# A change to a kernel

A Trainium2 kernel in raw Bass. Each change is traced through the code before it is run; then its result is given, and at the end why.

## The inputs

From the reference program:

~~~python
kernel_name = 'mk_adj_resnorm_d2_adj_r2_c3e8ef'
_drawn_inputs = setup_inputs
def setup_inputs(seed: int=0):
    np.random.seed(seed)
    _w = jnp.asarray
    def _rec_inputs():
        import jax
        import jax.numpy as jnp
        _gk = jax.random.key(seed)
        x = -0.000929 + 1 * jax.random.normal(jax.random.fold_in(_gk, 1), (8192, 128), jnp.float32)
        _a = jax.random.bernoulli(jax.random.fold_in(_gk, 2), 0.000244141, (8192, 8192))
        _a = jnp.logical_or(_a, jnp.swapaxes(_a, -1, -2))
        _a = jnp.logical_or(_a, jnp.eye(8192, dtype=bool))
        _af = _a.astype(jnp.float32)
        _af = _af * jax.random.uniform(jax.random.fold_in(_gk, 3), (8192, 8192), jnp.float32, 0.05, 1)
        adj = _af
        return (x, adj)
    x, adj = _rec_inputs()
    def _L0_gnn_setup():
        import jax, jax.numpy as jnp
        import numpy as np
        OVERFLOW_MARGIN = 1e-08
        N, D, OUT = (4096, 128, 128)
        key = jax.random.key(seed)
        k1, k2, k3 = jax.random.split(key, 3)
        values = jax.random.normal(k1, (N, D), dtype=jnp.float32)
        adjacency = jax.random.uniform(k2, (N, N), dtype=jnp.float32)
        W = jax.random.normal(k3, (D, OUT), dtype=jnp.float32) * 0.05
        b = jnp.zeros((OUT,), dtype=jnp.float32)
        return {'values': values, 'adjacency': adjacency, 'W': W, 'b': b}
    _L0_gnn_all = _L0_gnn_setup()
    _L0_gnn_in = {k: v for k, v in _L0_gnn_all.items() if k in ('W', 'b')}
    del _L0_gnn_all
    def _L1_gnn_setup():
        import jax, jax.numpy as jnp
        import numpy as np
        N = 8192
        C = 128
        F = 128
        key = jax.random.key(seed)
        k1, k2, k3, k4 = jax.random.split(key, 4)
        X = jax.random.normal(k1, (N, C), dtype=jnp.float32)
        adj = jax.random.uniform(k2, (N, N), dtype=jnp.float32)
        W = jax.random.normal(k3, (C, F), dtype=jnp.float32) * 0.05
        b = jax.random.normal(k4, (F,), dtype=jnp.float32) * 0.05
        return {'X': X, 'adj': adj, 'W': W, 'b': b}
    _L1_gnn_all = _L1_gnn_setup()
    _L1_gnn_in = {k: v for k, v in _L1_gnn_all.items() if k in ('W', 'b')}
    del _L1_gnn_all
    return {'x': x, 'adj': adj, 'L0_gnn_W': _L0_gnn_in['W'], 'L0_gnn_b': _L0_gnn_in['b'], 'L1_gnn_W': _L1_gnn_in['W'], 'L1_gnn_b': _L1_gnn_in['b']}
def setup_inputs(seed=0):
    import zlib
    import numpy as np
    out = dict(_drawn_inputs(seed))
    spreads = {'L0_gnn_b': (0.0, 0.1)}
    factors = {}
    for name, (base, spread) in spreads.items():
        noise = np.random.default_rng([zlib.crc32(name.encode()), seed]).standard_normal(out[name].shape)
        drawn = base * np.exp(spread * noise) if base else spread * noise
        out[name] = jnp.asarray(drawn.astype(out[name].dtype))
    for name, factor in factors.items():
        out[name] = (out[name] * factor).astype(out[name].dtype)
    return out
~~~

## The kernel

This version passes the check below. Parts that the changes do not touch are left out, as marked.

~~~python
from contextlib import ExitStack
import concourse.bass as bass
from concourse import mybir
P = 128
N = 8192
T = 512
Q = T // P
NB = N // T
TILE = Q * T
HALF = TILE // 2
HQ = Q // 2
NEAR = [3] * NB
FAR_PARTS = 4
OWN_SLOTS = 3
H_SLOTS, LENT1_SLOTS = 4, 14
SHORT_HELD = (5, 9, 10, 11, 12, 13)
LENT3_SLOTS = 6
RING = 4
MORE = 2
AHEAD = {1: 0, 2: 0, 3: 1}
BANKS = 6
W = P + 1
SPILLED, NAT_AT = 9, 7
NAT_BYTES = 16384
PANEL_TAIL = 4
FOLDED, SCALED, NEAR_EVERY, FLUSH_LAG = 2.0, 4.0, 0.7, 0.6
SPLIT_LAG = 2
PREPARE = 4
TURN_EVERY, TURN1_LAG, FEATURES1_LAG = 2, 3, 1
ROWS3 = [r for k in range(NB // 2) for r in (NB - 1 - k, k)]
ALU = mybir.AluOpType
ACT = mybir.ActivationFunctionType
AX = mybir.AxisListType
F32 = mybir.dt.float32
F32R = mybir.dt.float32r
def held(j):
    return min(j, NEAR[j])
def early(i, j):
    return i + held(j) >= j
def far_width(i):
    return T * len([j for j in range(i, NB) if not early(i, j)])
def far_pieces(i, t):
    width, out = far_width(i), []
    for q in range(Q):
        first, last = max(q * width, t * TILE), min((q + 1) * width, (t + 1) * TILE)
        if first < last:
            out.append((q, t - q * width // TILE, first - t * TILE, last - t * TILE))
    return out
def phase(r):
    near = [(1, r, j) for j in range(r, NB) if early(r, j)]
    far = [(0, r, t) for t in range(far_width(r) // T)]
    panel = [(1, i, r - 1) for i in range(r, NB)] if r else []
    half = len(far) // 2
    row = far[:half] + near + far[half:]
    if not panel:
        return row
    kept = min(PANEL_TAIL, len(panel) - 1)
    middle = panel[:len(panel) - kept]
    spread = sorted([((k + 0.5) / len(row), 1, e) for k, e in enumerate(row)] +
                    [((k + 0.5) / len(middle) if k else 0.3 / len(row), 0, e) for k, e in enumerate(middle)])
    return [e for _, _, e in spread] + panel[len(panel) - kept:]
def up(i):
    return NB - 1 - i
class Plan:
    def __init__(self):
        self.loads, self.row_end, self.phase_start = [], [], []
        for r in range(NB):
            self.phase_start.append(len(self.loads))
            self.loads += phase(r)
            needed = [n for n, (sweep, i, j) in enumerate(self.loads) if i == r]
            self.row_end.append(max(needed))
        self.loads += [(2, i, j) for i in reversed(range(NB - 1)) for j in reversed(range(i + 1, NB))]
        self.loads += [(3, i, j) for i in ROWS3 for j in reversed(range(i + 1))]
        number = {key: n for n, key in enumerate(self.loads)}
        self.takes, self.pe_before, self.degree_at = [], {}, []
        ready = [end + SCALED for end in self.row_end]
        steps = []
        for j in range(NB):
            steps.append((self.row_end[j] + FOLDED, 0, "row", j, j))
            for k in range(held(j) + 1):
                steps.append((ready[j] + NEAR_EVERY * k, 1, "near", j - k, j))
            for i in range(j + 1, NB):
                steps.append((max(number[(1, i, j)] + 0.5, ready[j]), 2, "panel", i, j))
        needs, order = [], []
        reached = 0
        for place, _, kind, i, j in sorted(steps):
            reached = max(reached, place)
            if kind == "row":
                self.pe_before.setdefault(len(self.takes), []).extend([("features0", j), ("degree", j)])
                self.degree_at.append(len(self.takes))
                continue
            needs.append(min(-int(-reached // 1), NB * NB - 1))
            order.append(reached)
            self.takes.append((number[(1, i, j)], i, j, (0,)))
        self.natives = len(self.takes)
        for sweep, i, j in self.loads[NB * NB:]:
            n = number[(sweep, i, j)]
            needs.append(max(n, needs[-1]))
            order.append(max(n, order[-1]))
            self.takes.append((n, i, j, (0, 1) if sweep == 2 and not early(i, j) else (1,)))
        self.end = len(self.takes)
        self.needs = needs
        self.row_takes = {i: [u for u in range(self.natives) if self.takes[u][1] == i] for i in range(NB)}
        self.left_takes = {i: [u for u in self.row_takes[i] if self.takes[u][2] < i] for i in range(NB)}
        for i in range(SPILLED):
            assert max(self.takes[u][2] for u in self.row_takes[i]) < i + NAT_AT
        self.group = []
        first, self.last = {}, {}
        for u, (n, i, j, layers) in enumerate(self.takes):
            of = {}
            for layer in layers:
                if u >= self.natives:
                    kind = "late0" if layer == 0 else ("right1" if j > i else "left1")
                    g = of[layer] = (kind, i)
                    first.setdefault(g, u)
                    self.last[g] = u
            self.group.append(of)
        self.first = first
        feature_needed = {}
        for u, (_, i, j, layers) in enumerate(self.takes):
            if 1 in layers:
                feature_needed.setdefault(j, u)
        self.late_rows = [i for i in reversed(range(NB)) if ("late0", i) in first]
        self.turn0, self.turn1, self.features1 = {}, {}, {}
        before = -TURN_EVERY
        for i in reversed(range(NB)):
            end = self.last[("late0", i)] if i in self.late_rows else self.row_takes[i][-1]
            need = feature_needed[i]
            before = self.turn0[i] = min(max(end + 2, before + TURN_EVERY), need)
            self.turn1[i] = min(before + TURN1_LAG, need)
            self.features1[i] = min(self.turn1[i] + FEATURES1_LAG, need)
        self.empty = {g: u + 1 for g, u in self.last.items()}
        self.turn_out = {}
        for m, i in enumerate(ROWS3):
            g = ("left1", i)
            if m >= 2:
                self.empty[g] = max(self.empty[g], self.turn_out[ROWS3[m - 2]])
            self.turn_out[i] = self.empty[g] + 1
            if m >= 1:
                self.turn_out[i] = max(self.turn_out[i], self.turn_out[ROWS3[m - 1]] + 2)
        for table, kind in ((self.turn0, "turn0"), (self.turn1, "turn1"), (self.features1, "features1")):
            for i in reversed(range(NB)):
                if kind != "turn0" or i in self.late_rows:
                    self.pe_before.setdefault(min(table[i], self.end), []).append((kind, i))
        for i in ROWS3:
            self.pe_before.setdefault(min(self.turn_out[i], self.end), []).append(("turn_out", i))
        self.bank, self.bank_turn = {}, {}
        ends, used = [-1] * BANKS, [0] * BANKS
        for g in sorted(first, key=lambda g: first[g]):
            b = min(range(BANKS), key=lambda b: ends[b])
            assert ends[b] <= first[g], (g, ends)
            self.bank[g], self.bank_turn[g] = b, used[b]
            ends[b] = self.empty[g]
            used[b] += 1
        self.visits_before = [max(v for v in range(2 * self.natives) if v % BANKS == b) + 1 for b in range(BANKS)]
        lo_order = []
        for u, (n, i, j, layers) in enumerate(self.takes):
            key = (order[u] + (FLUSH_LAG if u < self.natives else SPLIT_LAG), 0.3)
            lo_order.append(max(key, lo_order[-1] if lo_order else key))
        self.take_of = {n: u for u, (n, _, _, _) in enumerate(self.takes)}
        last_late0 = max(self.last[g] for g in self.last if g[0] == "late0")
        self.lent_again = last_late0
        holds = [None] * (OWN_SLOTS + LENT1_SLOTS + LENT3_SLOTS)
        self.slot, self.held_before = [], []
        for n, (sweep, i, j) in enumerate(self.loads):
            usable = list(range(OWN_SLOTS))
            if sweep < 2:
                usable += range(OWN_SLOTS, OWN_SLOTS + LENT1_SLOTS)
            if sweep == 3:
                usable += range(OWN_SLOTS + LENT1_SLOTS, OWN_SLOTS + LENT1_SLOTS + LENT3_SLOTS)
            def free_at(s):
                m = holds[s]
                if m is None:
                    return -1 if s < OWN_SLOTS + LENT1_SLOTS else needs[last_late0]
                if m not in self.take_of:
                    return m
                return needs[self.take_of[m]]
            def short(s):
                return s < OWN_SLOTS or s - OWN_SLOTS in SHORT_HELD
            fit = [s for s in usable if free_at(s) < n]
            assert fit, (n, self.loads[n], [free_at(s) for s in usable])
            lasting = sweep == 1 and j >= i
            s = min(fit, key=lambda s: (lasting and short(s), free_at(s), s))
            self.slot.append(s)
            self.held_before.append(holds[s])
            holds[s] = n
        def last_on(slots):
            return max([u for u in range(self.natives) if self.slot[self.takes[u][0]] - OWN_SLOTS in slots])
        self.feature_clear = {}
        for i in range(NB):
            over = [H_SLOTS + (o - NAT_BYTES) // (TILE * 4) for o in (i * T * 4, NB * T * 4 + i * T * 4) if o >= NAT_BYTES]
            self.feature_clear[i] = 2 * last_on(over) + 2 if over else 0
        first_use = {0: 2 * last_on(range(LENT1_SLOTS - 4, LENT1_SLOTS)) + 1, 2: 2 * last_on([0]) + 1,
                     3: 2 * last_late0 + 1}
        self.buffer, self.half_before, where = [], [], {}
        for u, (n, _, _, _) in enumerate(self.takes):
            sweep = self.loads[n][0]
            ring = [(0, b) for b in range(RING)] + ([(sweep, b) for b in range(MORE)] if sweep == 3 or u <= last_late0 else [])
            for half in range(2):
                if u < self.natives:
                    self.buffer.append(None)
                    self.half_before.append(None)
                    continue
                b = min(ring, key=lambda b: where.get(b, first_use[b[0]]))
                self.buffer.append(b)
                self.half_before.append(where.get(b, first_use[b[0]]))
                where[b] = 2 * u + half
        self.landings, seen = [], [0] * len(holds)
        self.summed, self.far_summed, total, far_total = [], [], 0, 0
        for n, (sweep, i, j) in enumerate(self.loads):
            seen[self.slot[n]] += 1
            self.landings.append(seen[self.slot[n]])
            first_of_more = sweep == 1 and j == i < NB - 1
            total += sweep == 1 and j >= i and not first_of_more
            far_total += sweep == 0
            self.summed.append(total + first_of_more)
            self.far_summed.append(far_total)
        inf = float("inf")
        def ahead(k, sub):
            return k + AHEAD[self.loads[self.takes[k][0]][0]] if sub and k < self.end else k
        def hi_key(k, sub):
            k = ahead(k, sub)
            return (order[k], 0.25, k, sub) if k < self.end else (inf, 0, k, sub)
        def lo_key(k, sub):
            k = ahead(k, sub)
            return (*lo_order[k], k, sub) if k < self.end else (inf, 0, k, sub)
        act, dve, pool = [], [], []
        for u in range(self.natives):
            dve.append((lo_key(u, 0), "flush", u))
        for u in range(self.natives, self.end):
            act.append((hi_key(u, 0), "high", u))
            dve.append((lo_key(u, 0), "low", u))
        for n in range(NB * NB):
            sweep, i, j = self.loads[n]
            if sweep == 0:
                act.append(((n, 0, 0, 0), "far", n))
            elif j >= i:
                dve.append(((n, 0, 0, 0), "sum", n))
        self.splits = [j for j in reversed(range(NB)) if any(not early(i, j) for i in range(j))]
        for j in self.splits:
            at = number[(2, max(i for i in range(j) if not early(i, j)), NB - 1)] - 2
            act.append(((at, 0.2, 0, 0), "split_high", j))
            dve.append(((at + SPLIT_LAG, 0.31, 0, 0), "split_low", j))
        for i in range(NB):
            row = self.row_end[i]
            dve.append(((row + 0.6, 0, 0, 0), "fold", i))
            dve.append(((row + FOLDED + 0.1, 0, 0, 0), "take_degree", i))
            pool.append(((self.degree_at[i], 0, 0), "root", i))
            dve.append(((row + SCALED - 0.8, 0, 0, 0), "make_scale", i))
            dve.append(((row + SCALED - 0.8, 1, 0, 0), "features0", i))
            if i < SPILLED:
                pool.append(((self.row_takes[i][-1] + 1, 1, 0), "store_nat", i))
        for g in self.last:
            k = self.empty[g]
            (act if g[0] in ("late0", "right1") else dve).append(
                ((hi_key if g[0] in ("late0", "right1") else lo_key)(k, 1), "empty_" + g[0], g[1]))
            if g[0] == "right1":
                pool.append(((k, 2, 0), "store_right1", g[1]))
        for i in reversed(range(NB)):
            k0, k1, k2 = self.turn0[i], self.turn1[i], self.features1[i]
            split = min(k0 + 1, k1)
            if i in self.late_rows:
                dve.append((lo_key(max(k0 - PREPARE, self.turn0[i + 1] + 1), 2), "prepare", i))
            dve.append((lo_key(k0, 3), "add_x", i))
            pool.append(((split, 4, 0), "rstd_x1", i))
            dve.append((lo_key(split, 5), "make_x1", i))
            act.append((hi_key(k1, 6), "x1_columns", i))
            act.append((hi_key(k2, 7), "features1_high", i))
            dve.append((lo_key(k2, 8), "features1_low", i))
            pool.append(((split, 5, 0), "store_x1", i))
            free = self.turn0[i + 2] if i + 2 < NB else self.degree_at[NB - 1]
            pool.append(((max(k0 - 5, free), 9, up(i)), "load_x", i))
        for m, i in enumerate(ROWS3):
            k = self.turn_out[i]
            dve.append((lo_key(k, 3), "add_x1", i))
            pool.append(((k + 1, 4, 0), "rstd_out", i))
            dve.append((lo_key(k + 1, 5), "make_shift", i))
            act.append((hi_key(k + 2, 5), "make_out", i))
            pool.append(((k + 2, 5, 0), "store_out", i))
            free = self.turn_out[ROWS3[m - 2]] if m >= 2 else self.features1[0]
            pool.append(((max(self.empty[("left1", i)] - 6, free), 9, m), "load_x1", i))
        self.act = [e[1:] for e in sorted(act)]
        self.dve = [e[1:] for e in sorted(dve)]
        self.pool = [e[1:] for e in sorted(pool)]
    def nth(self, engine, kinds):
        return {(kind, i): m for m, (kind, i) in enumerate(e for e in engine if e[0] in kinds)}
def gnn_kernel(
    nc: bass.Bass,
    x_rows: bass.AP,
    x_cols: bass.AP,
    adj_tiles: bass.AP,
    adj_far: bass.AP,
    w0: bass.AP,
    b0: bass.AP,
    w1: bass.AP,
    b1: bass.AP,
    out: bass.AP,
    x1_rows: bass.AP,
    sums_rows: bass.AP,
    nat_rows: bass.AP,
):
    plan = Plan()
    loads, takes, end = plan.loads, plan.takes, plan.end
    SLOTS = OWN_SLOTS + LENT1_SLOTS + LENT3_SLOTS
    with ExitStack() as ctx:
        def sem(name):
            return ctx.enter_context(nc.semaphore(name))
        top = [-(-nc.sbuf_base // 64) * 64]
        def at(offset, name, shape, dtype=F32):
            return nc.alloc_sbuf_tensor_at(name, shape, dtype, offset=offset)
        def take_bytes(nbytes):
            offset = top[0]
            top[0] += -(-nbytes // 64) * 64
            return offset
        def put(name, shape, dtype=F32):
            nbytes = 4
            for d in shape[1:]:
                nbytes *= d
            return at(take_bytes(nbytes), name, shape, dtype)
        feats, feats_w = NB * Q * P * 4, NB * Q * W * 4
        feat0_at, high0_at, feat1_at = take_bytes(feats_w), take_bytes(feats), take_bytes(2 * feats)
        feat0 = at(feat0_at, "feat0", [P, NB * Q, W])
        feat0_low = at(feat0_at, "feat0_low", [P, NB * Q, W], F32R)
        feat_low = [feat0_low[:, :, :P], at(feat1_at, "feat1_low", [P, NB * Q, P], F32R)[:, :, :]]
        feat_high = [at(high0_at, "feat0_high", [P, NB * Q, P], F32R)[:, :, :],
                     at(feat1_at + feats, "feat1_high", [P, NB * Q, P], F32R)[:, :, :]]
        nat_last = at(feat1_at, "nat_last", [P, (NB - SPILLED) * Q, W])
        ring_at = take_bytes(2 * RING * HALF * 4)
        high_ring = {0: at(ring_at, "high0", [P, RING, HALF], F32R)}
        low_ring = {0: at(ring_at + RING * HALF * 4, "low0", [P, RING, HALF], F32R)}
        own = put("own", [P, OWN_SLOTS, TILE])
        lent1_h = at(high0_at, "lent1_h", [P, H_SLOTS, TILE])
        lent1 = at(feat1_at + NAT_BYTES, "lent1", [P, LENT1_SLOTS - H_SLOTS, TILE])
        lent3 = at(feat0_at, "lent3", [P, LENT3_SLOTS, TILE])
        offset = feat0_at + LENT3_SLOTS * TILE * 4
        high_ring[2] = at(high0_at, "high2", [P, MORE, HALF], F32R)
        low_ring[2] = at(feat0_at, "low2", [P, MORE, HALF], F32R)
        high_ring[3] = at(offset, "high3", [P, MORE, HALF], F32R)
        low_ring[3] = at(offset + MORE * HALF * 4, "low3", [P, MORE, HALF], F32R)
        stage_at_byte = take_bytes(2 * T * 4)
        stage = at(stage_at_byte, "stage", [P, 2, T])
        o = at(stage_at_byte, "o", [P, 2, Q, P])
        scratch = take_bytes(8 * T * 4 + 64)
        run = at(scratch, "run", [P, TILE])
        rowsum = at(scratch + 16 * T, "rowsum", [P, T])
        x_t = at(scratch + 20 * T, "x_t", [P, 2, T])
        biased = at(scratch + 28 * T, "biased", [P, Q, P])
        x_in = at(scratch, "x_in", [P, 2, Q, P])
        nat_in = at(scratch + 8 * T, "nat_in", [P, 2, Q, W])
        sums_in = at(scratch + 8 * T, "sums_in", [P, 2, T])
        rest = scratch + 16 * T + 64
        h = at(rest, "h", [P, Q, P])
        x1 = at(rest + 4 * T, "x1", [P, Q, P])
# ... lines 354 to 376 left out
        def raw(n):
            s = plan.slot[n]
            if s < OWN_SLOTS:
                return own[:, s, :]
            s -= OWN_SLOTS
            if s < LENT1_SLOTS:
                return lent1_h[:, s, :] if s < H_SLOTS else lent1[:, s - H_SLOTS, :]
            return lent3[:, s - LENT1_SLOTS, :]
        def nat(i):
            if i < SPILLED:
                return feat0[:, (i + NAT_AT) * Q:(i + NAT_AT + 1) * Q, :]
            return nat_last[:, (i - SPILLED) * Q:(i - SPILLED + 1) * Q, :]
        def high(m):
            ring, b = plan.buffer[m]
            return high_ring[ring][:, b, :]
        def low(m):
            ring, b = plan.buffer[m]
            return low_ring[ring][:, b, :]
        acc = [ctx.enter_context(nc.psum_tensor(f"acc{b}", [P, T], F32)) for b in range(BANKS)]
        turned = ctx.enter_context(nc.psum_tensor("turned", [P, T], F32))
        mixed = ctx.enter_context(nc.psum_tensor("mixed", [P, T], F32))
# ... lines 398 to 449 left out
        stage_at = plan.nth(plan.act, ("empty_right1",))
        late = {i: m for m, i in enumerate(plan.late_rows)}
        third = {i: m for m, i in enumerate(ROWS3)}
        def ring_of_x(i):
            r = up(i) % 2
            loaded = sum(16 * (2 if k < SPILLED else 1) for k in range(i, NB) if up(k) % 2 == r)
            return r, loaded
        def ring_of_x1(i):
            r = third[i] % 2
            before = ring_of_x(0 if up(0) % 2 == r else 1)[1]
            loaded = sum(16 * (2 if k != NB - 1 else 1) for k in ROWS3[:third[i] + 1] if third[k] % 2 == r)
            return r, before + loaded
        block = ctx.enter_context(nc.Block())
        @block.sync
        def _(sp):
            sp.dma_start(w_sb[:, :], w0).then_inc(const_landed, 16)
            sp.dma_start(b_sb[:, :], b0.partition_broadcast(P)).then_inc(const_landed, 16)
            for n, (sweep, i, j) in enumerate(loads):
                if n in plan.phase_start:
                    k = plan.phase_start.index(n)
                    if k >= 2:
                        sp.wait_ge(mixed0_done, k - 1)
                    sp.dma_start(x_t[:, k % 2, :], x_cols[:, k * T:(k + 1) * T]).then_inc(x_t_landed[k % 2], 16)
                m = plan.held_before[n]
                if m is not None:
                    if loads[m][0] == 0:
                        sp.wait_ge(far_summed, plan.far_summed[m])
# ... lines 477 to 480 left out
                    else:
                        sp.wait_ge(low_ready, 2 * (plan.take_of[m] - plan.natives) + 2)
                elif plan.slot[n] >= OWN_SLOTS + LENT1_SLOTS:
                    sp.wait_ge(halves_used, 2 * plan.lent_again + 2)
                source = adj_far[plan.far_summed[n] - 1] if sweep == 0 else adj_tiles[i, j]
                sp.dma_start(raw(n), source).then_inc(tile_landed[plan.slot[n]], 16)
        @block.gpsimd
# ... lines 488 to 497 left out
            def stored(i):
                m = stage_at[("empty_right1", i)]
                pool.wait_ge(sums_stored[m % 2], 16 * (m // 2 + 1))
# ... lines 501 to 552 left out
        def _(pe):
            for u in range(end + 1):
# ... lines 555 to 607 left out
                if u == end:
                    break
                n, i, j, layers = takes[u]
                if u < plan.natives:
                    pe.wait_ge(feat0_ready, j + 1)
                    pe.wait_ge(tile_landed[plan.slot[n]], 16 * plan.landings[n])
# ... lines 614 to 624 left out
                    continue
                for layer in layers:
                    g = plan.group[u][layer]
                    if u == plan.first[g]:
# ... lines 629 to 632 left out
                    if layer == 0:
                        pe.wait_ge(split_ready, plan.splits.index(j) + 1)
                    else:
                        pe.wait_ge(feat1_ready, up(j) + 1)
                for half in range(2):
                    a_high, a_low = high(2 * u + half), low(2 * u + half)
                    pe.wait_ge(low_ready, 2 * (u - plan.natives) + half + 1)
                    if half == 1 and u == plan.last.get(("left1", i)):
                        bank = acc[plan.bank[("left1", i)]]
                        for q in range(Q):
                            for f in (feat_high[1], feat_low[1]):
                                nc.tensor.matmul(bank[:, q * P:(q + 1) * P], f[:, i * Q + q, :], ident_r[:, :],
                                                 start=False, stop=False,
                                                 skip_group_check=True)
                    for layer in layers:
                        g = plan.group[u][layer]
                        for c in range(HQ):
# ... lines 650 to 652 left out
                            bank = acc[plan.bank[g]][:, :]
                            nc.tensor.matmul(bank, f_high, a_high[:, chunk], start=(u == plan.first[g] and q == 0), stop=False)
                            nc.tensor.matmul(bank, f_high, a_low[:, chunk], start=False, stop=False)
                            mm = nc.tensor.matmul(bank, f_low, a_high[:, chunk], start=False,
                                                  stop=(u == plan.last[g] and q == Q - 1))
                    mm.then_inc(halves_used, 1)
        @block.scalar
        def _(act):
            for kind, i in plan.act:
                if kind == "high":
                    n = takes[i][0]
                    act.wait_ge(tile_landed[plan.slot[n]], 16 * plan.landings[n])
                    if i == plan.natives:
                        act.wait_ge(tile_summed, plan.summed[-1])
                        act.wait_ge(far_summed, plan.far_summed[-1])
                    for half in range(2):
                        m = 2 * i + half
                        act.wait_ge(halves_used, plan.half_before[m] + 1)
                        nc.scalar.copy(high(m), raw(n)[:, half * HALF:(half + 1) * HALF])\
                            .then_inc(high_ready, 1)
                elif kind == "far":
# ... lines 674 to 680 left out
                    ins.then_inc(far_summed, 1)
                elif kind == "split_high":
                    if i == plan.splits[0]:
                        act.wait_ge(halves_used, 2 * plan.natives)
                        act.wait_ge(tile_summed, plan.summed[-1])
                        act.wait_ge(far_summed, plan.far_summed[-1])
# ... lines 687 to 708 left out
                elif kind == "make_out":
# ... lines 710 to 713 left out
                    else:
                        for r in range(2):
                            act.wait_ge(sums_stored[r], 16 * len([k for k in stage_at.values() if k % 2 == r]))
                    for q in range(Q):
                        ins = nc.scalar.activation(o[:, m % 2, q, :], h[:, q, :], ACT.Identity, bias=shift[:, q:q + 1],
# ... lines 719 to 732 left out
        def _(dve):
            taken = [0]
            def then(ins):
                taken[0] += 1
                ins.then_inc(dve_step, 1)
                dve.wait_ge(dve_step, taken[0])
# ... lines 739 to 743 left out
            def moments_of_h():
                for q in range(Q):
                    ins = nc.vector.bn_stats(stats[:, q, :], h[:, q, :])
                then(ins)
                for q in range(Q):
                    ins = nc.vector.bn_aggr(moments[:, q, :], stats[:, q, :])
                then(ins)
                nc.vector.tensor_scalar(var[:, :], moments[:, :, 1], 1e-5, None, ALU.add).then_inc(var_ready, 1)
            def normalise(m, dst, done):
                dve.wait_ge(rstd_ready, m + 1)
                for q in range(Q):
                    ins = nc.vector.tensor_scalar(dst[:, q, :], h[:, q, :], moments[:, q, 0:1], rstd[:, q:q + 1],
                                                  ALU.subtract, ALU.mult)
                ins.then_inc(done, 1)
            held_back = []
            for kind, i in plan.dve:
                if kind == "low":
                    n = takes[i][0]
                    for half in range(2):
                        m = 2 * i + half
                        dve.wait_ge(high_ready, m - 2 * plan.natives + 1)
                        nc.vector.tensor_tensor(low(m), raw(n)[:, half * HALF:(half + 1) * HALF],
                                                high(m).bitcast(F32), ALU.subtract).then_inc(low_ready, 1)
                elif kind == "sum":
                    held_back.append(i)
                    if len(held_back) == 2:
                        if loads[i][1] > 0:
                            dve.wait_ge(row_folded, loads[i][1])
                        for n in held_back:
                            dve.wait_ge(tile_landed[plan.slot[n]], 16 * plan.landings[n])
                        nc.vector.tensor_tensor(run[:, :], raw(held_back[0]), raw(i), ALU.add).then_inc(tile_summed, 1)
                    elif len(held_back) > 2:
                        dve.wait_ge(tile_landed[plan.slot[i]], 16 * plan.landings[i])
                        dve.wait_ge(tile_summed, plan.summed[i] - 1)
                        nc.vector.tensor_tensor(run[:, :], run[:, :], raw(i), ALU.add).then_inc(tile_summed, 1)
                elif kind == "fold":
                    n = held_back[-1]
                    whole = run[:, :]
                    if len(held_back) == 1:
                        dve.wait_ge(tile_landed[plan.slot[n]], 16 * plan.landings[n])
                        dve.wait_ge(row_folded, i)
# ... lines 785 to 787 left out
                    then(nc.vector.tensor_tensor(run[:, :HALF], whole[:, :HALF], whole[:, HALF:], ALU.add))
                    if len(held_back) == 1:
                        dve.sem_inc(tile_summed, 1)
                    held_back.clear()
# ... lines 792 to 794 left out
                elif kind == "flush":
                    _, r, j, _ = takes[i]
                    before = [u for u in plan.row_takes[r] if u < i]
                    for half in range(2):
# ... lines 799 to 825 left out
                    for q in range(Q):
                        ins = nc.vector.tensor_tensor(biased[:, q, :], mixed_q[:, q, :], b_sb[:, :], ALU.add)
                    ins.then_inc(mixed0_used, 1)
                    dve.wait_ge(root_ready, i + 1)
                    then(nc.vector.tensor_tensor(inv[:, :, :], root[:, :, :], margin[:, :, :], ALU.add))
                    nc.vector.reciprocal(scale[:, i, :, :], inv[:, :, :]).then_inc(scale_ready, 1)
                elif kind == "features0":
                    dve.wait_ge(scale_ready, i + 1)
                    if i >= NAT_AT:
                        dve.wait_ge(nat_stored, 16 * (i - NAT_AT + 1))
                    nc.vector.memset(feat0[:, i * Q:(i + 1) * Q, P:W], 1.0)
                    for q in range(Q):
                        ins = nc.vector.tensor_scalar(feat0[:, i * Q + q, :P], biased[:, q, :],
                                                      scale[:, i, 0, q:q + 1], None, ALU.mult)
                    ins.then_inc(feat0_ready, 1)
                elif kind == "split_low":
                    k = plan.splits.index(i)
                    dve.wait_ge(split_high_ready, k + 1)
                    rows = slice(i * Q, (i + 1) * Q)
                    nc.vector.tensor_tensor(feat_low[0][:, rows, :], feat0[:, rows, :P],
                                            feat_high[0][:, rows, :].bitcast(F32), ALU.subtract).then_inc(split_ready, 1)
                elif kind == "prepare":
                    r, loaded = ring_of_x(i)
                    dve.wait_ge(x_landed[r], loaded)
                    if i >= SPILLED:
                        dve.wait_ge(visit_flushed, 2 * plan.row_takes[i][-1] + 2)
                    early_sums = nat_in[:, r] if i < SPILLED else nat(i)
                    for q in range(Q):
                        ins = nc.vector.scalar_tensor_tensor(
                            out=x_in[:, r, q, :], in0=early_sums[:, q, :P], scalar=scale[:, i, 0, q:q + 1],
                            in1=x_in[:, r, q, :], op0=ALU.mult, op1=ALU.add)
                    ins.then_inc(prepared, 1)
                elif kind == "add_x":
                    r, loaded = ring_of_x(i)
                    if i in late:
                        dve.wait_ge(turn0_done, late[i] + 1)
                        dve.wait_ge(prepared, late[i] + 1)
                    else:
                        dve.wait_ge(x_landed[r], loaded)
                        dve.wait_ge(visit_flushed, 2 * plan.row_takes[i][-1] + 2)
                    if i < NB - 1:
                        dve.wait_ge(x1_ready, up(i))
                    for q in range(Q):
                        ins = nc.vector.scalar_tensor_tensor(
                            out=h[:, q, :], in0=turned_q[:, q, :] if i in late else nat(i)[:, q, :P],
                            scalar=scale[:, i, 0, q:q + 1], in1=x_in[:, r, q, :], op0=ALU.mult, op1=ALU.add)
                    ins.then_inc(h_ready, 1)
                    dve.wait_ge(h_ready, up(i) + 1)
                    moments_of_h()
                elif kind == "make_x1":
                    if i < NB - 1:
                        dve.wait_ge(turn1_done, up(i))
                        dve.wait_ge(x1_stored, 16 * up(i))
                    normalise(norm[(kind, i)], x1, x1_ready)
                elif kind == "features1_low":
                    dve.wait_ge(feat1_high_ready, up(i) + 1)
                    for q in range(Q):
                        ins = nc.vector.scalar_tensor_tensor(
                            out=feat_low[1][:, i * Q + q, :], in0=mixed_q[:, q, :], scalar=scale[:, i, 1, q:q + 1],
                            in1=feat_high[1][:, i * Q + q, :].bitcast(F32), op0=ALU.mult, op1=ALU.subtract)
                    ins.then_inc(feat1_ready, 1)
                elif kind == "empty_left1":
                    g = ("left1", i)
                    b, m, (r, loaded) = plan.bank[g], third[i], ring_of_x1(i)
                    dve.wait_ge(halves_used, 2 * plan.last[g] + 2)
                    if m >= 2:
                        dve.wait_ge(turn_out_done, m - 1)
                    if i == NB - 1:
                        ins = nc.vector.tensor_copy(y_t[:, r, :], acc[b][:, :])
                    else:
                        dve.wait_ge(x_landed[r], loaded)
                        ins = nc.vector.tensor_tensor(y_t[:, r, :], acc[b][:, :], sums_in[:, r, :], ALU.add)
                    ins.then_inc(bank_emptied[b], 1)
                    dve.wait_ge(bank_emptied[b], plan.bank_turn[g] + 1)
                    dve.sem_inc(y_t_ready, 1)
                elif kind == "add_x1":
                    m, (r, loaded) = third[i], ring_of_x1(i)
                    dve.wait_ge(turn_out_done, m + 1)
                    if m == 0:
                        dve.wait_ge(x1_stored, 16 * NB)
                        dve.wait_ge(x1_ready, NB)
                    else:
                        dve.wait_ge(out_ready, m)
                    for q in range(Q):
                        ins = nc.vector.scalar_tensor_tensor(
                            out=z[:, q, :], in0=turned_q[:, q, :], scalar=scale[:, i, 1, q:q + 1],
                            in1=b_sb[:, :], op0=ALU.mult, op1=ALU.add)
                    ins.then_inc(z_ready, 1)
                    dve.wait_ge(z_ready, 2 * m + 1)
                    dve.wait_ge(x_landed[r], loaded)
                    nc.vector.scalar_tensor_tensor(out=h[:, :, :], in0=z[:, :, :], scalar=0.0,
                                                   in1=x_in[:, r], op0=ALU.max, op1=ALU.add).then_inc(z_ready, 1)
                    dve.wait_ge(z_ready, 2 * m + 2)
                    moments_of_h()
                elif kind == "make_shift":
                    dve.wait_ge(rstd_ready, norm[(kind, i)] + 1)
                    if third[i] >= 1:
                        dve.wait_ge(out_ready, third[i])
                    nc.vector.scalar_tensor_tensor(out=shift[:, :], in0=moments[:, :, 0], scalar=-1.0, in1=rstd[:, :],
                                                   op0=ALU.mult, op1=ALU.mult).then_inc(shift_ready, 1)
def kernel(x, adj, L0_gnn_W, L0_gnn_b, L1_gnn_W, L1_gnn_b):
    import numpy as _np
    import concourse.bacc as _bacc
    from concourse.bass_utils import run_bass_kernel_spmd as _run
    arrays = {
        "x_rows": _np.ascontiguousarray(_np.asarray(x).reshape(NB, Q, P, P).transpose(0, 2, 1, 3)),
        "x_cols": _np.ascontiguousarray(_np.asarray(x).T),
        "adj_tiles": _np.ascontiguousarray(
            _np.asarray(adj).reshape(NB, T, NB, Q, P).transpose(0, 2, 4, 3, 1)).reshape(NB, NB, P, TILE),
        "adj_far": _np.concatenate([
            _np.asarray(adj)[i * T:(i + 1) * T, N - far_width(i):].reshape(Q, P, far_width(i)).transpose(1, 0, 2)
            .reshape(P, -1, TILE).transpose(1, 0, 2) for i in range(NB) if far_width(i)]),
        "w0": _np.ascontiguousarray(L0_gnn_W),
        "b0": _np.ascontiguousarray(L0_gnn_b),
        "w1": _np.ascontiguousarray(L1_gnn_W),
        "b1": _np.ascontiguousarray(L1_gnn_b),
    }
    nc = _bacc.Bacc("TRN2", target_bir_lowering=False, num_devices=1, dynamic_dma_scratch_size=8192)
    args = [nc.dram_tensor(name, a.shape, F32, kind="ExternalInput").ap() for name, a in arrays.items()]
    args.append(nc.dram_tensor("out_rows", (NB, P, Q, P), F32, kind="ExternalOutput").ap())
    args.append(nc.dram_tensor("x1_rows", (NB, P, Q, P), F32, kind="Internal").ap())
    args.append(nc.dram_tensor("sums_rows", (NB, P, T), F32, kind="Internal").ap())
    args.append(nc.dram_tensor("nat_rows", (SPILLED, P, Q, W), F32, kind="Internal").ap())
    gnn_kernel(nc, *args)
    r = _run(nc, [arrays], core_ids=[0])
    got = r.results[0]["out_rows"]
    return _np.ascontiguousarray(got.transpose(0, 2, 1, 3)).reshape(N, P)
~~~

## The check

Each version is built for the chip and then run in the instruction-level simulator with its race detector on. The run must end, and the outputs must be finite and agree with the reference within bounds. A version can fail by a data race, a semaphore race, a deadlock, NaN or inf, wrong values, a read of memory that it has not written, or a refusal by the build. The simulator fills memory that was never written with NaN and refuses most reads of bytes that still belong to an earlier tile.

## Change 1, to the kernel above

~~~diff
--- before.py
+++ after.py
@@ -9,7 +9,7 @@
 TILE = Q * T
 HALF = TILE // 2
 HQ = Q // 2
-NEAR = [3] * NB
+NEAR = [3] * 12 + [2, 2, 2, 6]
 FAR_PARTS = 4
 OWN_SLOTS = 3
 H_SLOTS, LENT1_SLOTS = 4, 14
@@ -22,10 +22,11 @@
 W = P + 1
 SPILLED, NAT_AT = 9, 7
 NAT_BYTES = 16384
-PANEL_TAIL = 4
-FOLDED, SCALED, NEAR_EVERY, FLUSH_LAG = 2.0, 4.0, 0.7, 0.6
+PANEL_TAIL = 3
+FOLDED, SCALED, NEAR_EVERY, FLUSH_LAG = 2.0, 4.0, 1.2, 0.6
 SPLIT_LAG = 2
 PREPARE = 4
+LASTING = 15
 TURN_EVERY, TURN1_LAG, FEATURES1_LAG = 2, 3, 1
 ROWS3 = [r for k in range(NB // 2) for r in (NB - 1 - k, k)]
 ALU = mybir.AluOpType
@@ -179,7 +180,7 @@
                 return s < OWN_SLOTS or s - OWN_SLOTS in SHORT_HELD
             fit = [s for s in usable if free_at(s) < n]
             assert fit, (n, self.loads[n], [free_at(s) for s in usable])
-            lasting = sweep == 1 and j >= i
+            lasting = sweep == 1 and j >= i and j >= LASTING
             s = min(fit, key=lambda s: (lasting and short(s), free_at(s), s))
             self.slot.append(s)
             self.held_before.append(holds[s])
@@ -236,11 +237,12 @@
                 act.append(((n, 0, 0, 0), "far", n))
             elif j >= i:
                 dve.append(((n, 0, 0, 0), "sum", n))
-        self.splits = [j for j in reversed(range(NB)) if any(not early(i, j) for i in range(j))]
-        for j in self.splits:
-            at = number[(2, max(i for i in range(j) if not early(i, j)), NB - 1)] - 2
-            act.append(((at, 0.2, 0, 0), "split_high", j))
-            dve.append(((at + SPLIT_LAG, 0.31, 0, 0), "split_low", j))
+        split_at = {j: number[(2, max(i for i in range(j) if not early(i, j)), NB - 1)] - 2
+                    for j in reversed(range(NB)) if any(not early(i, j) for i in range(j))}
+        self.splits = sorted(split_at, key=lambda j: split_at[j])
+        for j, at in split_at.items():
+            act.append(((at, 0.2, self.splits.index(j), 0), "split_high", j))
+            dve.append(((at + SPLIT_LAG, 0.31, self.splits.index(j), 0), "split_low", j))
         for i in range(NB):
             row = self.row_end[i]
             dve.append(((row + 0.6, 0, 0, 0), "fold", i))
~~~

### Trace

1. Hunks in the diff's order.
 - `NEAR` goes from 3 everywhere to `[3] * 12 + [2, 2, 2, 6]`. It feeds `held`, `early`, `far_width`, `far_pieces`, `phase`, the near steps, the layers of the takes, the splits, and the host packing of `adj_far`.
 - `PANEL_TAIL` 4 to 3 and `NEAR_EVERY` 0.7 to 1.2 change the load order and take order.
 - `LASTING = 15` is new and narrows `lasting`, hence the slot choice among `own` and `lent1`.
 - The splits are now ordered by `split_at`, and the sort key gains the index. This touches `split_ready` and `split_high_ready`.

2. `early(i, j)` is `i + held(j) >= j`. Columns up to 11 are early for i >= j-3, columns 12, 13 and 14 for i >= j-2, and column 15 for i >= 9. The near and far sets from the diagonal rightwards are:
 - row 0: near 0..3, far 4..15.
 - row 8: near 8..11, since 8+3 >= 11; for 12, 8+2 = 10 < 12; for 15, 8+6 = 14 < 15. Far is 12, 13, 14, 15.
 - row 9: near 9, 10, 11 and 15 (9+6 = 15). Far is 12, 13, 14.
 - row 10: near 10, 11, 12, 15. Far is 13, 14.
 - row 11: near 11, 12, 13, 15. Far is 14.
 - row 12: near 12..15, far none. Rows 13 to 15 have no far either.
 Under the old value the near columns of row i were i..i+3 and the far set was always a suffix ending at 15. Rows 9, 10 and 11 no longer have that property.

3. Does any code rely on the far set being a suffix? `far_width(i)` returns only a count times T. The kernel's far loads are `(0, r, t)` for t up to `far_width(r) // T`, fetched as `adj_far[plan.far_summed[n] - 1]`. The columns are therefore chosen only on the host: `_np.asarray(adj)[i * T:(i + 1) * T, N - far_width(i):]`. That is the last `far_width(i)` columns.
 - row 8: width 2048, columns 6144..8191, which are blocks 12..15. This agrees with the far set.
 - row 9: width 1536, columns 6656..8191, which are blocks 13, 14, 15. The far set is 12, 13, 14.
 - row 10: width 1024, blocks 14, 15. The far set is 13, 14.
 - row 11: width 512, block 15. The far set is 14.
 The near loads of these rows are taken as `adj_tiles[i, j]`, with j = 15 among them. So block 15 comes in twice and one block (12, 13, 14 respectively) is missing.

4. Do the shapes hide or expose that? Row 9 gives `(Q, P, 1536)` to `(P, -1, 2048)`, which is 6144/2048 = 3 tiles, equal to the three far loads. Rows 10 and 11 give 2 and 1. The concatenation has as many tiles as `far_summed` counts, so no index is out of range and nothing is refused. `far_pieces` also uses only the width, consistently with the packing.

5. What are these tiles for? On VectorE, "sum" adds every loaded tile with j >= i into `run`, and "fold" reduces it towards the row sum. On ScalarE, "far" ends in `ins.then_inc(far_summed, 1)`. Sweep 0 tiles never enter `takes`: those come from `number[(1, i, j)]` and from sweeps 2 and 3. So a far tile's sole printed purpose is the row's degree. The "make_scale" branch turns `root` into `scale[:, i, :, :]` through `inv` and `reciprocal`. The lines summing the far pieces and joining the totals are left out, but they can see no column other than those packed, and the column block absent from both loads has no other source before `scale` is made. The left takes cover only j < i.

6. How large is the error? The adjacency is symmetrised from probability 0.000244, about 0.00049 per entry, or about 0.25 nonzeros per row in a 512-column block. About 22 % of rows have one in the missing block and about 22 % in the doubled one, with weights between 0.05 and 1 (the diagonal is likewise weighted). A typical degree is a few such weights, so around 40 % of the 1536 rows in blocks 9..11 get a degree off by a sizable part. `scale` multiplies both `feat0` and the aggregate in `add_x`, and layer 1 uses it again, so `out` moves well beyond rounding. Values stay finite: the diagonal is nonzero and is summed.

7. Does the new split order hold? For j = 14 the last non-early row is 11, for 13 it is 10, for 12 it is 9, for 15 it is 8, for 11 it is 7. Sweep 2 goes down the rows and (2, i, 15) opens each, so `split_at` rises in the order 14, 13, 12, 15, 11, and so on down to 4. The first take with layer 0 is (11, 14), which waits `plan.splits.index(j) + 1` = 1. Row 8 starts with j = 15 at index 3 and waits for 4. Both engines sort by the same order, and `if i == plan.splits[0]` follows the new first one. This hunk is coherent.

8. Do the sum counters survive row 9's gap? Its near list is 9, 10, 11, 15; the first load is still j == i, so `first_of_more` holds. Four tiles make three adds, and the second tile's branch reads both `held_back[0]` and the current one. Row 15 has a single tile, and `dve.sem_inc(tile_summed, 1)` supplies its count. `summed` agrees.

9. Is the spill layout kept? `assert max(...) < i + NAT_AT` for i < 9: row 8's widest native take is j = 11 < 15. Rows 9 and up, which hold the column 15 takes, use `nat_last`. The assertion passes, since 15 - 6 = 9 is exactly the first unspilled row.

10. Could slots run out? Tile (9, 15) is loaded in phase 9 and held until the near takes after row 15; likewise (10, 15), (11, 15). `lasting` now steers only these column 15 tiles off the short slots. Slots are guarded by `assert fit` and banks by `assert ends[b] <= first[g]`. Stepping all 392 or so loads by hand is not feasible, so a refusal there remains possible, though the constants look tuned together. The slot waits follow from `held_before`, through `far_summed` and `low_ready` where printed; lines 477 to 480 are left out.

11. Weighing: on every schedule that builds, the packing `N - far_width(i):` gives rows 9, 10 and 11 a wrong degree, and no wait or count notices it. A failed plan assertion would come earlier but is only a possibility. The forecast is a run that ends, with finite outputs that differ from the reference.

Verdict before the run: it gives wrong values (chance of passing: 4 in 100).

### Result

The version deadlocked.

~~~text
DeadlockException: Deadlock detected!
simulate(): machine quiescent with 14 timeline(s) still parked — deadlock:
  Core 0: DVE waits for ACT, ACT waits for PE, PE waits for DVE.
  Core 0: DVE is stuck at I-14213 (TensorTensor, kernel.py:847): split_high_ready (Sem143) is 0 and must be >= 1. ACT I-10866 (TensorCopy, kernel.py:689) would add 1, but comes 1 instruction after I-10865, where ACT is stuck; 11 more instructions would add to it.
  Core 0: ACT is stuck at I-10865 (EventSemaphore, just before kernel.py:689): halves_used (Sem140) is 352 and must be >= 356. PE I-5286 (Matmult, kernel.py:624) would add 1, but comes 12 instructions after I-5272, where PE is stuck; 515 more instructions would add to it.
  Core 0: PE is stuck at I-5272 (Matmult, kernel.py:590): x1_ready (Sem166) is 0 and must be >= 1. DVE I-14224 (TensorScalarPtr, kernel.py:757) would add 1, but comes 8 instructions after I-14213, where DVE is stuck; 15 more instructions would add to it.
  Core 0: SP is stuck at I-683 (DMACopy, kernel.py:488): low_ready (Sem139) 
~~~

## Trying a fix

ACT waits before `split_high` for `2 * plan.natives` = 356; PE stands at 352, before take 176, at `x1_ready`. Row 15's last native take is 171, so `turn0` = 173 and `turn1` = 176. DVE has `split_low` of column 14 at 260 + 2 = 262, but `make_x1` at order[174] + 0.6 = 263.2; `split_low` waits for ACT. `NEAR_EVERY` and the last `NEAR` entry stretch column 15's takes to 266.2, past the split. Delaying `turn1` alone would likely leave take 177 waiting for flush 174, also at 263.2. Both split keys therefore need a floor: the last native order on ACT, its flush order on DVE, still ahead of `low` 178. Separately, the packing fault of step 3 still stands; pack the blocks that `early` rejects.

~~~diff
--- before.py
+++ after.py
@@ -242,6 +242,7 @@
         self.splits = sorted(split_at, key=lambda j: split_at[j])
         for j, at in split_at.items():
-            act.append(((at, 0.2, self.splits.index(j), 0), "split_high", j))
-            dve.append(((at + SPLIT_LAG, 0.31, self.splits.index(j), 0), "split_low", j))
+            last = self.natives - 1
+            act.append(((max(at, order[last]), 0.2, self.splits.index(j), 0), "split_high", j))
+            dve.append(((max(at + SPLIT_LAG, lo_order[last][0]), 0.31, self.splits.index(j), 0), "split_low", j))
         for i in range(NB):
             row = self.row_end[i]
@@ -936,5 +937,6 @@
             _np.asarray(adj).reshape(NB, T, NB, Q, P).transpose(0, 2, 4, 3, 1)).reshape(NB, NB, P, TILE),
         "adj_far": _np.concatenate([
-            _np.asarray(adj)[i * T:(i + 1) * T, N - far_width(i):].reshape(Q, P, far_width(i)).transpose(1, 0, 2)
+            _np.asarray(adj).reshape(NB, T, NB, T)[i][:, [j for j in range(i, NB) if not early(i, j)]]
+            .reshape(Q, P, far_width(i)).transpose(1, 0, 2)
             .reshape(P, -1, TILE).transpose(1, 0, 2) for i in range(NB) if far_width(i)]),
         "w0": _np.ascontiguousarray(L0_gnn_W),
~~~

ACT now reaches `x1_columns` of row 15 at 265 before the first split at 266.2; DVE flushes every native take and makes `x1` before 266.8. PE can then supply count 356, and both splits precede the conversions of take 178. The packed tiles match the near loads and keep their count. The remaining risk is an overlap or a wait in left-out lines, now that row 15 turns before the native takes end; success is more likely than not. Chance of passing: 80 in 100.

The patched version passed the check.

The run confirms the two hunks together; neither was tested alone, and the patched version was not run on a chip. The floors cure the cycle, giving up only the earlier places of the splits of columns 14 and 13. "before 266.8" is loose by one flush: take 177's has key 266.8 itself, and 0.3 sorts it ahead of 0.31. The remark on delaying `turn1` alone rests on left-out lines.

## Why change 1 failed

An in-order queue must not put a wait for all native takes, direct or through another engine's queue, ahead of work that those takes need. Before the change column 15's four near takes, 174 to 177, ended at 261.1; `make_x1`, at 261.7, preceded `split_low`, and `turn1` was 178. The rule comes from the code and the message. The Trainium skill's PSUM page calls the VectorE and ScalarE queues strict FIFO and has matmuls start and complete in order, so a chip would hang too (not run).

The trace in hindsight. Step 7 went wrong in its last sentence: "This hunk is coherent". It never placed the splits against the native takes or `make_x1`. The wait `act.wait_ge(halves_used, 2 * plan.natives)` was in print, and so were `self.turn1` and the DVE keys. Step 1 listed `NEAR_EVERY`, but no step worked its times out.

Step 10's "392 or so loads" is wrong: 256 + 120 + 136 = 512.

The packing fault of steps 3 to 6 stands in the printed code, though the first run stopped before any values could be compared. The patched version packs the blocks that `early` rejects. Step 11 was right that every schedule that builds gets those degrees wrong, but it forecast a run that ends without showing that it does.

To carry over. When a change stretches the order values of one group of takes, recompute the queue keys of events placed by another scale, such as load numbers, and follow each wait for "all native takes" back through the other engines' queues.
